# A change to a kernel

A Trainium2 kernel in raw Bass. Each change is traced through the code before it is run; then its result is given, and at the end why.

## The inputs

From the reference program:

~~~python
kernel_name = 'mk_flamingo_gated_d1_seqx_r8_4a3878'
~~~

The reference program's inputs, by name, type and shape:

~~~text
x: float32 [16, 128, 128]
ctx_1024: float32 [16, 128, 128]
g_xattn: float32 [1]
g_ffn: float32 [1]
L0_xattn_Wq: float32 [128, 128]
L0_xattn_bq: float32 [128]
L0_xattn_Wk: float32 [128, 128]
L0_xattn_bk: float32 [128]
L0_xattn_Wv: float32 [128, 128]
L0_xattn_bv: float32 [128]
L0_xattn_Wo: float32 [128, 128]
L0_xattn_bo: float32 [128]
L0_ffn_gate_w: float32 [128, 8]
L0_ffn_gate_b: float32 [8]
L0_ffn_w1: float32 [8, 128, 512]
L0_ffn_b1: float32 [8, 512]
L0_ffn_w2: float32 [8, 512, 128]
L0_ffn_b2: float32 [8, 128]
~~~

## The kernel

This version passes the check below. Parts that the changes do not touch are left out, as marked.

~~~python
import numpy as np
import concourse.bass as bass
from concourse import mybir
from contextlib import ExitStack
SEQS, QLEN, D = 16, 128, 128
HEADS, HD = 16, 8
EXPERTS, HID = 8, 512
TOKENS = SEQS * QLEN
P = 128
CHUNK = 4
CT = CHUNK * QLEN
CHUNKS = SEQS // CHUNK
PAIRS = HEADS // 2
TERMS = 6
STACK = 2 * TERMS * HD
NPART = 3
VW = HD + 1
HC = HID // P
CAP = TOKENS + P
TILES = TOKENS // P + EXPERTS - 1
RW = 2 * D + 1
WROW = HID + HC * D + HC
EPS = 1e-5
Q_TERM = [0, 0, 0, 1, 1, 2]
K_TERM = [0, 1, 2, 0, 1, 0]
def build(nc, io):
    fp32, bf16 = mybir.dt.float32, mybir.dt.bfloat16
    i32, u32 = mybir.dt.int32, mybir.dt.uint32
    ALU, ACT, AX = mybir.AluOpType, mybir.ActivationFunctionType, mybir.AxisListType
    ds = bass.ds
    parts_dram = {n: nc.dram_tensor(f"{n}_parts_dram", [2, NPART, HD * PAIRS, TOKENS], bf16, kind="Internal").ap()
                  for n in "kq"}
    rows_dram = nc.dram_tensor("rows_dram", [EXPERTS * CAP + P, RW], fp32, kind="Internal").ap()
    with ExitStack() as ctx:
        def sb(name, shape, dt=fp32):
            return ctx.enter_context(nc.sbuf_tensor(name, shape, dt))
        def sem(name):
            return ctx.enter_context(nc.semaphore(name))
# ... lines 39 to 43 left out
        gates = sb("gates", [P, 2])
        identb = sb("identb", [P, P], bf16)
        before = sb("before", [P, P], bf16)
        onesb = sb("onesb", [P, P], bf16)
        eights = sb("eights", [P, EXPERTS])
        region = sb("region", [P, EXPERTS])
        upto = sb("upto", [P, EXPERTS, EXPERTS])
        tiles_no = sb("tiles_no", [P, TILES])
        token_no = sb("token_no", [P, SEQS], i32)
        spare = sb("spare", [P, RW])
# ... lines 54 to 60 left out
        eps = sb("eps", [P, 1])
        xn = sb("xn", [P, CHUNK, D])
        xnT = sb("xnT", [P, CT])
        proj = {n: sb(f"{n}_proj", [P, CT]) for n in "kq"}
        rest = sb("rest", [P, CT])
        part = {n: sb(f"{n}_part", [P, NPART, CT], bf16) for n in "kq"}
        qst = sb("qst", [STACK + 2, PAIRS, 2, TOKENS], bf16)
        kst = sb("kst", [STACK + 2, PAIRS, TOKENS], bf16)
        vall = sb("vall", [P, SEQS, HEADS, VW])
        vcur = [sb(f"vcur{u}", [P, HEADS, VW]) for u in range(2)]
        smax = [sb(f"smax{u}", [P, HEADS]) for u in range(2)]
        nmax = [sb(f"nmax{u}", [P, 2, HEADS], bf16) for u in range(2)]
        nmaxT = [sb(f"nmaxT{u}", [2 * HEADS, P], bf16) for u in range(2)]
# ... lines 74 to 92 left out
        ntiles, ends, adjust = (sb(n, [P, EXPERTS]) for n in ("ntiles", "ends", "adjust"))
        tab8 = sb("tab8", [P, EXPERTS, EXPERTS])
        past = sb("past", [P, TILES, EXPERTS])
        past2 = sb("past2", [P, TILES, EXPERTS])
        tile_e, tile_r = sb("tile_e", [P, TILES]), sb("tile_r", [P, TILES])
        tab = sb("tab", [1, 2 * TILES + EXPERTS], i32)
        R = 3
        wexp = [sb(f"wexp{u}", [P, WROW]) for u in range(R)]
        b2x = [sb(f"b2x{u}", [P, D]) for u in range(R)]
        rows = [sb(f"rows{u}", [P, RW]) for u in range(R)]
        rowsT = [sb(f"rowsT{u}", [P, P]) for u in range(R)]
        hidT = [sb(f"hidT{u}", [P, HC, P]) for u in range(R)]
        yb = sb("yb", [P, D])
        result = [x[:, u, :] for u in range(R)]
        bank = [ctx.enter_context(nc.psum_tensor(f"bank{i}", [P, CT], fp32)) for i in range(8)]
        s_w = sem("weights_loaded")
        s_xin = sem("x_loaded")
        s_cin = sem("ctx_loaded")
        s_gates = sem("gates_ready")
        s_zero = sem("stack_zeroed")
# ... lines 113 to 128 left out
        s_s1 = sem("score_quarters_ready")
# ... lines 130 to 134 left out
        s_s2 = sem("shifted_quarters_ready")
# ... lines 136 to 156 left out
        s_rank = sem("ranks_ready")
        s_routed = sem("routed_rows_ready")
        s_scat = sem("routed_rows_scattered")
        s_tab = sem("tile_table_ready")
        s_pad = sem("pads_stored")
        s_tile = [sem(f"tile_loaded_{u}") for u in range(R)]
        s_tt = sem("rows_transposed")
        s_ttc = sem("rowsT_ready")
        s_up = sem("hidden_ready")
        s_ra = sem("relu_by_act")
        s_rv = sem("relu_by_dve")
        s_down = sem("expert_out_ready")
        s_yb = sem("biased_out_ready")
        s_res = sem("result_ready")
        s_out = [sem(f"result_stored_{u}") for u in range(R)]
        class Order:
            def __init__(self, eng):
                self.eng, self.n, self.base = eng, 0, 0
            def after(self, ins):
                self.n += 1
                ins.then_inc(s_chain, 1)
                self.eng.wait_ge(s_chain, self.base + self.n)
            def loop(self, i, length, since):
                self.base, self.n = since + i * length, 0
        def wait(eng, s, value):
            if not (isinstance(value, int) and value <= 0):
                eng.wait_ge(s, value)
        class Item:
            def __init__(self, n, lag, ring, i=None):
                if i is None:
                    self.no = n - lag
                    self.u, self.lap = self.no % ring, self.no // ring
                else:
                    k = n - lag
                    self.no, self.u, self.lap = ring * i + k, k % ring, i + k // ring
        def pipeline(eng, items, first, ring, one_step):
            def straight(n):
                one_step(lambda lag: Item(n, lag, ring) if 0 <= n - lag < items else None)
            for n in range(first):
                straight(n)
            with eng.Fori(0, (items - first) // ring) as i:
                for k in range(ring):
                    one_step(lambda lag: Item(first + k, lag, ring, i))
            for n in range(items, items + first):
                straight(n)
        LAG_MT, LAG_S2, LAG_PV, LAG_OUT = 1, 2, 3, 4
        LAG_UP, LAG_DOWN = 1, 2
        QUARTERS = 4
        def attention(eng, one_step):
            pipeline(eng, SEQS, LAG_OUT, 2, one_step)
        def experts(eng, one_step):
            pipeline(eng, TILES, LAG_DOWN + R, R, one_step)
        def tok(b):
            return ds(b * QLEN, QLEN)
        WEIGHTS = (("wq", wq), ("wk", wk), ("wv", wv), ("wo", wo), ("ident", ident), ("bq", bq), ("bk", bk),
                   ("identb", identb), ("before", before), ("gate_w", gate_w), ("eights", eights),
                   ("region", region), ("tiles_no", tiles_no), ("token_no", token_no), ("spare", spare))
        ROWS = (("bv", bv), ("bo", bo), ("gate_b", gate_b))
        ALL_W = 16 * (len(WEIGHTS) + 1 + len(ROWS) + 2)
        LOADS = 2 * (TERMS + 3)
        block = ctx.enter_context(nc.Block())
        @block.sync
        def _(sp):
            for c in range(CHUNKS):
                wait(sp, s_xin, 16 * c)
                sp.dma_start(x[:, CHUNK * c:CHUNK * (c + 1), :], io["x"][:, CHUNK * c:CHUNK * (c + 1), :]).then_inc(s_xin, 16)
                if c == 0:
                    for name, dst in WEIGHTS[:9]:
                        sp.dma_start(dst[:, :], io[name]).then_inc(s_w, 16)
            for c in range(CHUNKS):
                cols = ds(c * CT, CT)
                for n in "kq":
                    sp.wait_ge(s_part[n], c + 1)
                    for hp in range(2):
                        sp.dma_start(parts_dram[n][hp, :, :, cols].rearrange("s p t -> p s t"),
                                     part[n][64 * hp:64 * (hp + 1), :, :]).then_inc(s_store[n], 16)
                    sp.wait_ge(s_store[n], 32 * (c + 1))
                    if n == "q":
                        sp.wait_ge(s_zero, c + 1)
                    for hp in range(2):
                        src = parts_dram[n][hp].rearrange("s (d g) t -> (s d) g t", g=PAIRS)
                        row = hp * TERMS * HD
                        if n == "k":
                            for s0, parts in ((0, 3), (3, 2), (5, 1)):
                                sp.dma_start(kst[row + s0 * HD:row + (s0 + parts) * HD, :, cols],
                                             src[0:parts * HD, :, cols]).then_inc(s_stack, 16)
                        else:
                            for s, k in enumerate(Q_TERM):
                                sp.dma_start(qst[row + s * HD:row + (s + 1) * HD, :, hp, cols],
                                             src[k * HD:(k + 1) * HD, :, cols]).then_inc(s_stack, 16)
                sp.wait_ge(s_stack, 16 * LOADS * (c + 1))
                sp.sem_inc(s_seq, CHUNK)
            def one_step(item):
                if m := item(LAG_MT):
                    sp.wait_ge(s_mtc, m.no + 1)
                    sp.dma_start(qst[STACK:STACK + 2, :, :, tok(m.no)].rearrange("s g h t -> s (g h) t"),
                                 nmaxT[m.u][:, :]).then_inc(s_mrow[m.u], 16)
            attention(sp, one_step)
            sp.wait_ge(s_tab, 1)
            for e in range(EXPERTS):
                first = sp.value_load(tab[0:1, 2 * TILES + e:2 * TILES + e + 1], min_val=0, max_val=EXPERTS * CAP)
                sp.dma_start(rows_dram[ds(first, P), :], spare[:, :]).then_inc(s_pad, 16)
            sp.wait_ge(s_pad, 16 * EXPERTS)
            sp.wait_ge(s_spare, 16)
            sp.wait_ge(s_scat, 16 * SEQS)
            def load(item):
                if t := item(0):
                    e = sp.value_load(tab[0:1, ds(t.no, 1)], min_val=0, max_val=EXPERTS - 1)
                    first = sp.value_load(tab[0:1, ds(t.no + TILES, 1)], min_val=0, max_val=EXPERTS * CAP)
                    wait(sp, s_out[t.u], 16 * t.lap)
                    sp.dma_start(rows[t.u][:, :], rows_dram[ds(first, P), :]).then_inc(s_tile[t.u], 16)
                    sp.dma_start(wexp[t.u][:, :], io["wexp"][ds(e * P, P), :]).then_inc(s_tile[t.u], 16)
                    sp.dma_start(b2x[t.u][:, :], io["b2"][ds(e, 1), :].to_broadcast([P, D])).then_inc(s_tile[t.u], 16)
            experts(sp, load)
        @block.gpsimd
        def _(pool):
            u32z = qst[0:STACK, :, :, :].bitcast(u32)
            for c in range(CHUNKS):
                nc.gpsimd.memset(u32z[:, :, :, c * CT // 2:(c + 1) * CT // 2], 0).then_inc(s_zero, 1)
            pool.wait_ge(s_w, ALL_W)
            pool.dma_start(rows_dram[EXPERTS * CAP:EXPERTS * CAP + P, :], spare[:, :]).then_inc(s_spare, 16)
            for c in range(CHUNKS):
                pool.wait_ge(s_routed, c + 1)
                for t in range(CHUNK):
                    pool.indirect_dma_start(rows_dram, bass.IndirectOffsetOnAxis(ap=rowpos[:, t:t + 1], axis=0),
                                            routed[:, t, :], None).then_inc(s_scat, 16)
            for t in range(TILES):
                pool.wait_ge(s_res, t + 1)
                pool.indirect_dma_start(io["out"], bass.IndirectOffsetOnAxis(
                    ap=rows[t % R][:, 2 * D:RW].bitcast(u32), axis=0), result[t % R], None,
                    bounds_check=TOKENS - 1, oob_is_err=False).then_inc(s_out[t % R], 16)
            for u in range(R):
                pool.wait_ge(s_out[u], 16 * len(range(u, TILES, R)))
        @block.scalar
        def _(act):
            act.dma_start(ctxT[:, :], io["ctxT"]).then_inc(s_cin, 16)
            for name, dst in WEIGHTS[9:]:
                act.dma_start(dst[:, :], io[name]).then_inc(s_w, 16)
            act.dma_start(upto[:, :, :].rearrange("p a b -> p (a b)"), io["upto"]).then_inc(s_w, 16)
            for name, dst in ROWS:
                act.dma_start(dst[:, :], io[name].to_broadcast([P, dst.shape[1]])).then_inc(s_w, 16)
            for k, name in enumerate(("g_xattn", "g_ffn")):
                act.dma_start(gate_in[:, k:k + 1], io[name].to_broadcast([P, 1])).then_inc(s_w, 16)
            act.wait_ge(s_w, ALL_W)
            nc.scalar.activation(gates[:, :], gate_in[:, :], ACT.Tanh).then_inc(s_gates, 1)
            act.wait_ge(s_ones, 1)
            with act.Fori(0, CHUNKS) as c:
                act.wait_ge(s_var, c + 1)
                nc.scalar.activation(std[:, :], mv[:, :, 1], ACT.Sqrt, bias=eps[:, :]).then_inc(s_std, 1)
                act.wait_ge(s_xt, c + 1)
                act.wait_ge(s_proj["q"], c)
                nc.scalar.activation(xnT[:, :], bank[0][:, :], ACT.Copy).then_inc(s_xtc, 1)
                for n, b_, bias in (("k", 1, bk), ("q", 2, bq)):
                    act.wait_ge(s_proj[n], c + 1)
# ... lines 311 to 314 left out
            def one_step(item):
                if m := item(LAG_MT):
                    act.wait_ge(s_mt, m.no + 1)
                    wait(act, s_mrow[m.u], 16 * m.lap)
                    nc.scalar.activation(nmaxT[m.u][:, :], bank[6][0:2 * HEADS, 0:P // 2].bitcast(bf16), ACT.Copy)\
                      .then_inc(s_mtc, 1)
                for h in range(2):
                    if s := item(LAG_S2):
                        if h == 0:
                            wait(act, s_pv, s.no - 1)
                        for t in (2 * h, 2 * h + 1):
                            act.wait_ge(s_s2, QUARTERS * s.no + t + 1)
                            nc.scalar.activation(probs[s.u][:, 4 * t:4 * t + 4, :].rearrange("p h q -> p (h q)"),
                                                 bank[2 + t % 2][:, :], ACT.Exp, scale=HD ** -0.5).then_inc(s_exp, 1)
                    if h == 0 and (o := item(LAG_OUT)):
                        act.wait_ge(s_ht, o.no + 1)
                        wait(act, s_wo, o.no)
                        nc.scalar.activation(headsT[:, :], bank[6][:, 128:256], ACT.Copy).then_inc(s_htc, 1)
                if v := item(LAG_PV):
                    act.wait_ge(s_pv, v.no + 1)
                    wait(act, s_ott, v.no - 1)
                    nc.scalar.activation(oT[v.u][:, :], bank[4][:, :], ACT.Copy).then_inc(s_ot, 1)
            attention(act, one_step)
            act.wait_ge(s_var2, 1)
            nc.scalar.activation(std2[:, :], mv2[:, :, 1], ACT.Sqrt, bias=eps[:, :]).then_inc(s_std2, 1)
            with act.Fori(0, CHUNKS) as c:
                act.wait_ge(s_rxt, c + 1)
                act.wait_ge(s_gate, c)
                nc.scalar.activation(xnT[:, :], bank[0][:, :], ACT.Copy).then_inc(s_rxtc, 1)
                act.wait_ge(s_shift, c + 1)
                nc.scalar.activation(escore[:, :, :].rearrange("p t e -> p (t e)"),
                                     logit[:, :, :].rearrange("p t e -> p (t e)"), ACT.Exp).then_inc(s_gexp, 1)
            def expert_step(item):
                if t := item(0):
                    act.wait_ge(s_tt, t.no + 1)
                    wait(act, s_up, t.no - R + 1)
                    nc.scalar.activation(rowsT[t.u][:, :], bank[0][:, 0:P], ACT.Copy).then_inc(s_ttc, 1)
                if k := item(LAG_UP):
                    act.wait_ge(s_up, k.no + 1)
                    wait(act, s_down, k.no - R + 1)
                    for c in range(2):
                        bias = wexp[k.u][:, HID + HC * D + c:HID + HC * D + c + 1]
                        ins = nc.scalar.activation(hidT[k.u][:, c, :], bank[1 + k.u][:, c * P:(c + 1) * P], ACT.Relu,
                                                   bias=bias)
                    ins.then_inc(s_ra, 1)
            experts(act, expert_step)
        @block.vector
        def _(dve):
            order = Order(dve)
            V = nc.vector
# ... lines 365 to 372 left out
            L_PREP = 6
            for c in range(CHUNKS):
# ... lines 375 to 389 left out
                for n in "kq":
# ... lines 391 to 396 left out
                    order.after(V.tensor_copy(part[n][:, 1, :], rest[:, :]))
                    V.tensor_tensor(part[n][:, 2, :], rest[:, :], part[n][:, 1, :], ALU.subtract).then_inc(s_part[n], 1)
            assert order.n == L_PREP
            order.base, order.n = L_PREP * CHUNKS, 0
            dve.wait_ge(s_gates, 1)
            for c in range(CHUNKS):
                dve.wait_ge(s_v, c + 1)
                V.tensor_tensor(vall[:, CHUNK * c:CHUNK * (c + 1), :, 0:HD],
                                bank[4 + c][:, :].rearrange("p (b h d) -> p b h d", b=CHUNK, h=HEADS),
                                bv[:, :].rearrange("p (h d) -> p h d", h=HEADS).unsqueeze(1)
                                .to_broadcast([P, CHUNK, HEADS, HD]), ALU.add).then_inc(s_vc, 1)
            order.after(V.tensor_scalar(bo[:, :], bo[:, :], gates[:, 0:1], None, ALU.mult))
            order.after(V.tensor_tensor(x[:, :, :], x[:, :, :], bo[:, :].unsqueeze(1).to_broadcast([P, SEQS, D]), ALU.add))
            dve.wait_ge(s_vc, CHUNKS)
            V.memset(bank[4][:, :], 0.0).then_inc(s_vc, 1)
            def one_step(item):
                if v := item(LAG_PV):
                    wait(dve, s_pv, v.no - 1)
                    V.tensor_copy(vcur[v.u][:, :, :].rearrange("p h w -> p (h w)"),
                                  vall[:, ds(v.no, 1), :, :].rearrange("p b h w -> p (b h w)")).then_inc(s_vcur, 1)
                if o := item(LAG_OUT):
                    dve.wait_ge(s_ott, o.no + 1)
                    wide = bank[5][:, :].rearrange("p (h w) -> p h w", w=32)
                    V.reciprocal(rsum[:, :], wide[:, :, HD]).then_inc(s_rs, 1)
                    dve.wait_ge(s_rs, o.no + 1)
                    wait(dve, s_ht, o.no)
                    V.tensor_tensor(heads_out[:, :, :], wide[:, :, 0:HD],
                                    rsum[:, :].unsqueeze(2).to_broadcast([P, HEADS, HD]), ALU.mult).then_inc(s_norm, 1)
                for h in range(2):
                    if m := item(0):
                        for t in (2 * h, 2 * h + 1):
                            dve.wait_ge(s_s1, QUARTERS * m.no + t + 1)
                            V.reduce_max(smax[m.u][:, 4 * t:4 * t + 4],
                                         bank[t % 2][:, :].rearrange("p (h k) -> p h k", h=4), axis=AX.X).then_inc(s_mx, 1)
                    if h == 0 and o:
                        dve.wait_ge(s_wo, o.no + 1)
                        row = ds(o.no, 1)
                        V.scalar_tensor_tensor(out=x1[:, row, :].rearrange("p a d -> p (a d)"), in0=bank[7][:, 0:D],
                                               scalar=gates[:, 0:1], in1=x[:, row, :].rearrange("p a d -> p (a d)"),
                                               op0=ALU.mult, op1=ALU.add).then_inc(s_x1, 1)
                if m:
                    wait(dve, s_mt, m.no - 1)
                    dve.wait_ge(s_mx, QUARTERS * (m.no + 1))
                    V.tensor_scalar(nmax[m.u][:, 0, :], smax[m.u][:, :], -1.0, None, ALU.mult).then_inc(s_nh, 1)
                    dve.wait_ge(s_nh, m.no + 1)
                    V.scalar_tensor_tensor(out=nmax[m.u][:, 1, :], in0=smax[m.u][:, :], scalar=-1.0,
                                           in1=nmax[m.u][:, 0, :], op0=ALU.mult, op1=ALU.subtract).then_inc(s_nm, 1)
# ... lines 444 to 455 left out
            def wide4(a):
                return a[:, :].unsqueeze(2).to_broadcast(E8)
            def all4(a):
                return a[:, :].unsqueeze(1).to_broadcast(E8)
# ... lines 460 to 520 left out
            ET = [P, TILES, EXPERTS]
            order.after(V.tensor_scalar(adjust[:, :], ntiles[:, :], -float(P), float(CAP), ALU.mult, ALU.add))
            order.after(V.tensor_tensor(past[:, :, :], ends[:, :].unsqueeze(1).to_broadcast(ET),
                                        tiles_no[:, :].unsqueeze(2).to_broadcast(ET), ALU.is_le))
            order.after(V.reduce_sum(tile_e[:, :], past[:, :, :], axis=AX.X))
            order.after(V.tensor_tensor(past2[:, :, :], past[:, :, :], adjust[:, :].unsqueeze(1).to_broadcast(ET), ALU.mult))
            order.after(V.reduce_sum(tile_r[:, :], past2[:, :, :], axis=AX.X))
            order.after(V.scalar_tensor_tensor(out=tile_r[:, :], in0=tiles_no[:, :], scalar=float(P), in1=tile_r[:, :],
                                               op0=ALU.mult, op1=ALU.add))
            V.tensor_scalar(tab[:, 0:TILES], tile_e[0:1, :], float(EXPERTS - 1), None, ALU.min)
            V.tensor_scalar(tab[:, TILES:2 * TILES], tile_r[0:1, :], float(EXPERTS * CAP), None, ALU.min)
            V.tensor_tensor(tab[:, 2 * TILES:], region[0:1, :], count[0:1, :], ALU.add).then_inc(s_tab, 1)
            def expert_step(item):
                if k := item(LAG_UP):
                    dve.wait_ge(s_up, k.no + 1)
                    wait(dve, s_down, k.no - R + 1)
                    for c in range(2, HC):
                        bias = wexp[k.u][:, HID + HC * D + c:HID + HC * D + c + 1]
                        ins = V.tensor_scalar(hidT[k.u][:, c, :], bank[4 + k.u][:, (c - 2) * P:(c - 1) * P], bias, 0.0,
                                              ALU.add, ALU.max)
                    ins.then_inc(s_rv, 1)
                if d := item(LAG_DOWN):
                    dve.wait_ge(s_down, d.no + 1)
                    wait(dve, s_res, d.no)
                    V.tensor_tensor(yb[:, :], bank[7][:, 0:D], b2x[d.u][:, :], ALU.add).then_inc(s_yb, 1)
                    dve.wait_ge(s_yb, d.no + 1)
                    wait(dve, s_out[d.u], 16 * d.lap)
                    V.scalar_tensor_tensor(out=result[d.u], in0=yb[:, :], scalar=gates[:, 1:2],
                                           in1=rows[d.u][:, 0:D], op0=ALU.mult, op1=ALU.add).then_inc(s_res, 1)
            experts(dve, expert_step)
        @block.tensor
        def _(pe):
            M = nc.tensor.matmul
            pe.wait_ge(s_w, ALL_W)
# ... lines 555 to 561 left out
            with pe.Fori(0, CHUNKS) as c:
                pe.wait_ge(s_evac["k"], c)
                M(bank[1][:, :], wk[:, :], ctxT[:, ds(c * CT, CT)], start=True, stop=True).then_inc(s_proj["k"], 1)
                pe.wait_ge(s_xn, c + 1)
                for t in range(CHUNK):
# ... lines 567 to 569 left out
                pe.wait_ge(s_evac["q"], c)
                M(bank[2][:, :], wq[:, :], xnT[:, :], start=True, stop=True).then_inc(s_proj["q"], 1)
            pe.wait_ge(s_evac["q"], CHUNKS)
            pe.wait_ge(s_vc, CHUNKS + 1)
            def one_step(item):
                if m := item(LAG_MT):
                    pe.wait_ge(s_nm, m.no + 1)
                    wait(pe, s_htc, m.no - (LAG_OUT - LAG_MT))
                    wait(pe, s_mtc, m.no)
                    nc.tensor.transpose(bank[6][0:2 * HEADS, 0:P // 2].bitcast(bf16),
                                        nmax[m.u][:, :, :].rearrange("p s h -> p (s h)"), identb[:, :]).then_inc(s_mt, 1)
                s, o, q = item(LAG_S2), item(LAG_OUT), item(0)
                for h in range(2):
                    if s:
                        if h == 0:
                            pe.wait_ge(s_mrow[s.u], 16 * (s.lap + 1))
                        for t in (2 * h, 2 * h + 1):
                            wait(pe, s_exp, QUARTERS * s.no + t - 1)
                            for k in range(2):
                                g = 2 * t + k
                                ins = M(bank[2 + t % 2][:, 256 * k:256 * (k + 1)], kst[:, g, tok(s.no)],
                                        qst[:, g, :, tok(s.no)], start=True, stop=True)
                            ins.then_inc(s_s2, 1)
                    if o and h == 0:
                        pe.wait_ge(s_ot, o.no + 1)
                        wait(pe, s_norm, o.no)
                        for t in range(QUARTERS):
                            ins = nc.tensor.transpose(bank[5][:, t * P:(t + 1) * P], oT[o.u][:, t * P:(t + 1) * P], ident[:, :])
                        ins.then_inc(s_ott, 1)
                    if o and h == 1:
                        pe.wait_ge(s_htc, o.no + 1)
                        wait(pe, s_x1, o.no)
                        M(bank[7][:, 0:D], headsT[:, :], wo[:, :], start=True, stop=True).then_inc(s_wo, 1)
                    if q:
                        for t in (2 * h, 2 * h + 1):
                            if t == 0:
                                pe.wait_ge(s_seq, q.no + 1)
                            wait(pe, s_mx, QUARTERS * q.no + t - 1)
                            for k in range(4):
                                g, hp = 2 * t + k // 2, k % 2
                                ins = M(bank[t % 2][:, k * P:(k + 1) * P], qst[0:STACK, g, hp, tok(q.no)],
                                        kst[0:STACK, g, tok(q.no)], start=True, stop=True)
                            ins.then_inc(s_s1, 1)
                    if o and h == 0:
                        pe.wait_ge(s_norm, o.no + 1)
                        pe.wait_ge(s_mtc, o.no + LAG_OUT if not isinstance(o.no, int) else min(o.no + LAG_OUT, SEQS))
                        nc.tensor.transpose(bank[6][:, 128:256], heads_out[:, :, :].rearrange("p h d -> p (h d)"),
                                            ident[:, :]).then_inc(s_ht, 1)
                if v := item(LAG_PV):
                    pe.wait_ge(s_vcur, v.no + 1)
                    wait(pe, s_ot, v.no)
                    for t in range(QUARTERS):
                        pe.wait_ge(s_exp, QUARTERS * v.no + t + 1)
                        for j in range(4):
                            ins = M(bank[4][32 * j:32 * j + VW, t * P:(t + 1) * P], vcur[v.u][:, 4 * t + j, :],
                                    probs[v.u][:, 4 * t + j, :], start=True, stop=True)
                    ins.then_inc(s_pv, 1)
# ... lines 627 to 642 left out
                M(ranks, before[:, :], chosenb[:, :, :], start=True, stop=False)
                for t in range(CHUNK):
                    n = CHUNK - t
                    ins = M(ranks[:, t + 1:, :], onesb[:, :], chosenb[:, t:t + 1, :].to_broadcast([P, n, EXPERTS]),
                            start=False, stop=t == CHUNK - 1)
                ins.then_inc(s_rank, 1)
            def expert_step(item):
                if t := item(0):
                    pe.wait_ge(s_tile[t.u], 48 * (t.lap + 1))
                    wait(pe, s_ttc, t.no)
                    nc.tensor.transpose(bank[0][:, 0:P], rows[t.u][:, D:2 * D], ident[:, :]).then_inc(s_tt, 1)
                if k := item(LAG_UP):
                    pe.wait_ge(s_ttc, k.no + 1)
                    wait(pe, s_ra, k.no - R + 1)
                    wait(pe, s_rv, k.no - R + 1)
                    for c in range(HC):
                        out = bank[1 + k.u][:, c * P:(c + 1) * P] if c < 2 else bank[4 + k.u][:, (c - 2) * P:(c - 1) * P]
                        ins = M(out, wexp[k.u][:, c * P:(c + 1) * P], rowsT[k.u][:, :], start=True, stop=True)
                    ins.then_inc(s_up, 1)
                if d := item(LAG_DOWN):
                    pe.wait_ge(s_ra, d.no + 1)
                    pe.wait_ge(s_rv, d.no + 1)
                    wait(pe, s_yb, d.no)
                    for c in range(HC):
                        ins = M(bank[7][:, 0:D], hidT[d.u][:, c, :], wexp[d.u][:, HID + c * D:HID + (c + 1) * D],
                                start=c == 0, stop=c == HC - 1)
                    ins.then_inc(s_down, 1)
            experts(pe, expert_step)
def kernel(x, ctx_1024, g_xattn, g_ffn, L0_xattn_Wq, L0_xattn_bq, L0_xattn_Wk, L0_xattn_bk, L0_xattn_Wv, L0_xattn_bv,
           L0_xattn_Wo, L0_xattn_bo, L0_ffn_gate_w, L0_ffn_gate_b, L0_ffn_w1, L0_ffn_b1, L0_ffn_w2, L0_ffn_b2):
    import concourse.bacc as bacc
    from concourse.bass_utils import run_bass_kernel_spmd
    import ml_dtypes
    a = {k: np.asarray(v) for k, v in dict(
        x=x, ctx=ctx_1024, wq=L0_xattn_Wq, bq=L0_xattn_bq, wk=L0_xattn_Wk, bk=L0_xattn_bk, wv=L0_xattn_Wv,
        bv=L0_xattn_bv, wo=L0_xattn_Wo, bo=L0_xattn_bo, gw=L0_ffn_gate_w, gb=L0_ffn_gate_b, w1=L0_ffn_w1,
        b1=L0_ffn_b1, w2=L0_ffn_w2, b2=L0_ffn_b2, gx=g_xattn, gf=g_ffn).items()}
    def by_parity(w):
        return w.reshape(PAIRS, 2, HD, -1).transpose(1, 2, 0, 3).reshape(D, -1)
    f, e = np.float32, np.arange(EXPERTS)
    spare = np.zeros((P, RW), f)
    spare[:, 2 * D] = np.full(P, TOKENS, np.int32).view(f)
    arrays = {
        "x": a["x"].transpose(1, 0, 2), "ctxT": a["ctx"].transpose(2, 0, 1).reshape(D, TOKENS),
        "wq": by_parity(a["wq"]).T, "wk": by_parity(a["wk"]).T, "wv": a["wv"].T, "wo": a["wo"].T,
        "bq": by_parity(a["bq"]), "bk": by_parity(a["bk"]), "bv": a["bv"][None], "bo": a["bo"][None],
        "g_xattn": a["gx"][None], "g_ffn": a["gf"][None], "gate_w": a["gw"], "gate_b": a["gb"][None],
        "wexp": np.concatenate([a["w1"], a["w2"].reshape(EXPERTS, HC, P, D).transpose(0, 2, 1, 3).reshape(EXPERTS, P, HC * D),
                                a["b1"].reshape(EXPERTS, HC, P).transpose(0, 2, 1)], axis=2).reshape(EXPERTS * P, WROW),
        "b2": a["b2"],
        "ident": np.eye(P, dtype=f), "identb": np.eye(P, dtype=ml_dtypes.bfloat16),
        "before": np.triu(np.ones((P, P)), 1).astype(ml_dtypes.bfloat16),
        "eights": np.tile((EXPERTS - e).astype(f), (P, 1)), "region": np.tile((e * CAP).astype(f), (P, 1)),
        "upto": np.tile((e[None, :] <= e[:, None]).astype(f).reshape(1, -1), (P, 1)),
        "tiles_no": np.tile(np.arange(TILES, dtype=f), (P, 1)),
        "token_no": (np.arange(SEQS)[None, :] * P + np.arange(P)[:, None]).astype(np.int32),
        "spare": spare,
    }
    nc = bacc.Bacc("TRN2", target_bir_lowering=False, num_devices=1)
    io, feed = {}, {}
    for name, v in arrays.items():
        v = np.ascontiguousarray(v)
        feed[f"in_{name}"] = v
        io[name] = nc.dram_tensor(f"in_{name}", v.shape, mybir.dt.from_np(v.dtype), kind="ExternalInput").ap()
    io["out"] = nc.dram_tensor("out", [TOKENS, D], mybir.dt.float32, kind="ExternalOutput").ap()
    build(nc, io)
    r = run_bass_kernel_spmd(nc, [feed], core_ids=[0])
    return r.results[0]["out"].reshape(SEQS, QLEN, D)
~~~

## The check

Each version is built for the chip and then run in the instruction-level simulator with its race detector on. The run must end, and the outputs must be finite and agree with the reference within bounds. A version can fail by a data race, a semaphore race, a deadlock, NaN or inf, wrong values, a read of memory that it has not written, or a refusal by the build. The simulator fills memory that was never written with NaN and refuses most reads of bytes that still belong to an earlier tile.

## Change 1, to the kernel above

~~~diff
--- before.py
+++ after.py
@@ -64,7 +64,7 @@
         proj = {n: sb(f"{n}_proj", [P, CT]) for n in "kq"}
         rest = sb("rest", [P, CT])
         part = {n: sb(f"{n}_part", [P, NPART, CT], bf16) for n in "kq"}
-        qst = sb("qst", [STACK + 2, PAIRS, 2, TOKENS], bf16)
+        qst = sb("qst", [P, PAIRS, 2, TOKENS], bf16)
         kst = sb("kst", [STACK + 2, PAIRS, TOKENS], bf16)
         vall = sb("vall", [P, SEQS, HEADS, VW])
         vcur = [sb(f"vcur{u}", [P, HEADS, VW]) for u in range(2)]
@@ -96,14 +96,24 @@
         past2 = sb("past2", [P, TILES, EXPERTS])
         tile_e, tile_r = sb("tile_e", [P, TILES]), sb("tile_r", [P, TILES])
         tab = sb("tab", [1, 2 * TILES + EXPERTS], i32)
-        R = 3
-        wexp = [sb(f"wexp{u}", [P, WROW]) for u in range(R)]
-        b2x = [sb(f"b2x{u}", [P, D]) for u in range(R)]
-        rows = [sb(f"rows{u}", [P, RW]) for u in range(R)]
-        rowsT = [sb(f"rowsT{u}", [P, P]) for u in range(R)]
-        hidT = [sb(f"hidT{u}", [P, HC, P]) for u in range(R)]
-        yb = sb("yb", [P, D])
-        result = [x[:, u, :] for u in range(R)]
+        R = 5
+        space, used = qst[:, :, :, :].rearrange("p g h t -> p (g h t)").bitcast(fp32), [0]
+        def take(n):
+            used[0] += n
+            assert used[0] <= PAIRS * TOKENS
+            return space[:, used[0] - n:used[0]]
+        wexp = take(EXPERTS * WROW).rearrange("p (e w) -> p e w", e=EXPERTS)
+        w1cur = [take(HID + HC) for u in range(R)]
+        rows = [take(RW) for u in range(R)]
+        rowsT = [take(P) for u in range(R)]
+        hidT = [take(HC * P).rearrange("p (c t) -> p c t", c=HC) for u in range(R)]
+        result = [take(D) for u in range(R)]
+        tokens = [sb(f"tokens{u}", [P, 1], i32) for u in range(R)]
+        b2f, b2r = sb("b2f", [P, D]), sb("b2r", [P, D])
+        b2p = sb("b2p", [P, D], bf16)
+        b2m = sb("b2m", [P, D], bf16)
+        my_expert = sb("my_expert", [P, 1])
+        pick = sb("pick", [P, TILES], bf16)
         bank = [ctx.enter_context(nc.psum_tensor(f"bank{i}", [P, CT], fp32)) for i in range(8)]
         s_w = sem("weights_loaded")
         s_xin = sem("x_loaded")
@@ -160,13 +170,15 @@
         s_tab = sem("tile_table_ready")
         s_pad = sem("pads_stored")
         s_tile = [sem(f"tile_loaded_{u}") for u in range(R)]
+        s_wexp = sem("expert_weights_loaded")
+        s_w1 = sem("w1_in_place")
+        s_b2 = sem("b2_split")
         s_tt = sem("rows_transposed")
         s_ttc = sem("rowsT_ready")
         s_up = sem("hidden_ready")
         s_ra = sem("relu_by_act")
         s_rv = sem("relu_by_dve")
         s_down = sem("expert_out_ready")
-        s_yb = sem("biased_out_ready")
         s_res = sem("result_ready")
         s_out = [sem(f"result_stored_{u}") for u in range(R)]
         class Order:
@@ -185,10 +197,10 @@
             def __init__(self, n, lag, ring, i=None):
                 if i is None:
                     self.no = n - lag
-                    self.u, self.lap = self.no % ring, self.no // ring
+                    self.u, self.lap, self.no2 = self.no % ring, self.no // ring, self.no % 2
                 else:
                     k = n - lag
-                    self.no, self.u, self.lap = ring * i + k, k % ring, i + k // ring
+                    self.no, self.u, self.lap, self.no2 = ring * i + k, k % ring, i + k // ring, k % 2
         def pipeline(eng, items, first, ring, one_step):
             def straight(n):
                 one_step(lambda lag: Item(n, lag, ring) if 0 <= n - lag < items else None)
@@ -202,18 +214,24 @@
         LAG_MT, LAG_S2, LAG_PV, LAG_OUT = 1, 2, 3, 4
         LAG_UP, LAG_DOWN = 1, 2
         QUARTERS = 4
+        EXPERTS_FIRST = 8
+        assert (TILES - EXPERTS_FIRST) % R == 0 and EXPERTS_FIRST >= LAG_DOWN + R - 1
         def attention(eng, one_step):
             pipeline(eng, SEQS, LAG_OUT, 2, one_step)
         def experts(eng, one_step):
-            pipeline(eng, TILES, LAG_DOWN + R, R, one_step)
+            pipeline(eng, TILES, EXPERTS_FIRST, R, one_step)
         def tok(b):
             return ds(b * QLEN, QLEN)
         WEIGHTS = (("wq", wq), ("wk", wk), ("wv", wv), ("wo", wo), ("ident", ident), ("bq", bq), ("bk", bk),
                    ("identb", identb), ("before", before), ("gate_w", gate_w), ("eights", eights),
-                   ("region", region), ("tiles_no", tiles_no), ("token_no", token_no), ("spare", spare))
+                   ("region", region), ("b2f", b2f), ("my_expert", my_expert), ("tiles_no", tiles_no), ("token_no", token_no), ("spare", spare))
         ROWS = (("bv", bv), ("bo", bo), ("gate_b", gate_b))
         ALL_W = 16 * (len(WEIGHTS) + 1 + len(ROWS) + 2)
         LOADS = 2 * (TERMS + 3)
+        def pads(eng, parity):
+            for e in range(parity, EXPERTS, 2):
+                first = eng.value_load(tab[0:1, 2 * TILES + e:2 * TILES + e + 1], min_val=0, max_val=EXPERTS * CAP)
+                eng.dma_start(rows_dram[ds(first, P), :], spare[:, :]).then_inc(s_pad, 16)
         block = ctx.enter_context(nc.Block())
         @block.sync
         def _(sp):
@@ -252,21 +270,20 @@
                     sp.dma_start(qst[STACK:STACK + 2, :, :, tok(m.no)].rearrange("s g h t -> s (g h) t"),
                                  nmaxT[m.u][:, :]).then_inc(s_mrow[m.u], 16)
             attention(sp, one_step)
+            sp.wait_ge(s_s1, QUARTERS * SEQS)
+            sp.wait_ge(s_s2, QUARTERS * SEQS)
+            for e in range(EXPERTS):
+                sp.dma_start(wexp[:, e, :], io["wexp"][e * P:(e + 1) * P, :]).then_inc(s_wexp, 16)
             sp.wait_ge(s_tab, 1)
-            for e in range(EXPERTS):
-                first = sp.value_load(tab[0:1, 2 * TILES + e:2 * TILES + e + 1], min_val=0, max_val=EXPERTS * CAP)
-                sp.dma_start(rows_dram[ds(first, P), :], spare[:, :]).then_inc(s_pad, 16)
+            pads(sp, 0)
             sp.wait_ge(s_pad, 16 * EXPERTS)
             sp.wait_ge(s_spare, 16)
             sp.wait_ge(s_scat, 16 * SEQS)
             def load(item):
                 if t := item(0):
-                    e = sp.value_load(tab[0:1, ds(t.no, 1)], min_val=0, max_val=EXPERTS - 1)
                     first = sp.value_load(tab[0:1, ds(t.no + TILES, 1)], min_val=0, max_val=EXPERTS * CAP)
-                    wait(sp, s_out[t.u], 16 * t.lap)
-                    sp.dma_start(rows[t.u][:, :], rows_dram[ds(first, P), :]).then_inc(s_tile[t.u], 16)
-                    sp.dma_start(wexp[t.u][:, :], io["wexp"][ds(e * P, P), :]).then_inc(s_tile[t.u], 16)
-                    sp.dma_start(b2x[t.u][:, :], io["b2"][ds(e, 1), :].to_broadcast([P, D])).then_inc(s_tile[t.u], 16)
+                    wait(sp, s_res, t.no - R + 1)
+                    sp.dma_start(rows[t.u], rows_dram[ds(first, P), :]).then_inc(s_tile[t.u], 16)
             experts(sp, load)
         @block.gpsimd
         def _(pool):
@@ -283,7 +300,7 @@
             for t in range(TILES):
                 pool.wait_ge(s_res, t + 1)
                 pool.indirect_dma_start(io["out"], bass.IndirectOffsetOnAxis(
-                    ap=rows[t % R][:, 2 * D:RW].bitcast(u32), axis=0), result[t % R], None,
+                    ap=tokens[t % R][:, :].bitcast(u32), axis=0), result[t % R], None,
                     bounds_check=TOKENS - 1, oob_is_err=False).then_inc(s_out[t % R], 16)
             for u in range(R):
                 pool.wait_ge(s_out[u], 16 * len(range(u, TILES, R)))
@@ -344,18 +361,19 @@
                 act.wait_ge(s_shift, c + 1)
                 nc.scalar.activation(escore[:, :, :].rearrange("p t e -> p (t e)"),
                                      logit[:, :, :].rearrange("p t e -> p (t e)"), ACT.Exp).then_inc(s_gexp, 1)
+            act.wait_ge(s_tab, 1)
+            pads(act, 1)
             def expert_step(item):
                 if t := item(0):
                     act.wait_ge(s_tt, t.no + 1)
                     wait(act, s_up, t.no - R + 1)
-                    nc.scalar.activation(rowsT[t.u][:, :], bank[0][:, 0:P], ACT.Copy).then_inc(s_ttc, 1)
+                    nc.scalar.activation(rowsT[t.u], bank[0][:, 0:P], ACT.Copy).then_inc(s_ttc, 1)
                 if k := item(LAG_UP):
                     act.wait_ge(s_up, k.no + 1)
                     wait(act, s_down, k.no - R + 1)
                     for c in range(2):
-                        bias = wexp[k.u][:, HID + HC * D + c:HID + HC * D + c + 1]
-                        ins = nc.scalar.activation(hidT[k.u][:, c, :], bank[1 + k.u][:, c * P:(c + 1) * P], ACT.Relu,
-                                                   bias=bias)
+                        ins = nc.scalar.activation(hidT[k.u][:, c, :], bank[1 + k.no2][:, c * P:(c + 1) * P], ACT.Relu,
+                                                   bias=w1cur[k.u][:, HID + c:HID + c + 1])
                     ins.then_inc(s_ra, 1)
             experts(act, expert_step)
         @block.vector
@@ -409,6 +427,12 @@
             order.after(V.tensor_tensor(x[:, :, :], x[:, :, :], bo[:, :].unsqueeze(1).to_broadcast([P, SEQS, D]), ALU.add))
             dve.wait_ge(s_vc, CHUNKS)
             V.memset(bank[4][:, :], 0.0).then_inc(s_vc, 1)
+            parts3 = [slice(32 * k, 32 * k + EXPERTS) for k in range(NPART)]
+            order.after(V.tensor_copy(b2p[:, :], b2f[:, :]))
+            order.after(V.tensor_tensor(b2r[:, :], b2f[:, :], b2p[:, :], ALU.subtract))
+            order.after(V.tensor_copy(b2m[:, :], b2r[:, :]))
+            V.tensor_copy(b2p[parts3[1], :], b2m[parts3[1], :])
+            V.tensor_tensor(b2p[parts3[2], :], b2r[parts3[2], :], b2m[parts3[2], :], ALU.subtract).then_inc(s_b2, 1)
             def one_step(item):
                 if v := item(LAG_PV):
                     wait(dve, s_pv, v.no - 1)
@@ -527,25 +551,30 @@
             order.after(V.reduce_sum(tile_r[:, :], past2[:, :, :], axis=AX.X))
             order.after(V.scalar_tensor_tensor(out=tile_r[:, :], in0=tiles_no[:, :], scalar=float(P), in1=tile_r[:, :],
                                                op0=ALU.mult, op1=ALU.add))
+            order.after(V.tensor_scalar(tile_e[:, :], tile_e[:, :], float(EXPERTS - 1), None, ALU.min))
+            V.tensor_scalar(pick[:, :], tile_e[:, :], my_expert[:, :], None, ALU.is_equal)
             V.tensor_scalar(tab[:, 0:TILES], tile_e[0:1, :], float(EXPERTS - 1), None, ALU.min)
             V.tensor_scalar(tab[:, TILES:2 * TILES], tile_r[0:1, :], float(EXPERTS * CAP), None, ALU.min)
             V.tensor_tensor(tab[:, 2 * TILES:], region[0:1, :], count[0:1, :], ALU.add).then_inc(s_tab, 1)
+            dve.wait_ge(s_wexp, 16 * EXPERTS)
             def expert_step(item):
+                if t := item(0):
+                    e = dve.value_load(tab[0:1, ds(t.no, 1)], min_val=0, max_val=EXPERTS - 1)
+                    wait(dve, s_down, t.no - R + 1)
+                    wait(dve, s_rv, t.no - R + 1)
+                    V.tensor_copy(w1cur[t.u], wexp[:, ds(e, 1), HC * D:WROW].rearrange("p a w -> p (a w)")).then_inc(s_w1, 1)
                 if k := item(LAG_UP):
                     dve.wait_ge(s_up, k.no + 1)
-                    wait(dve, s_down, k.no - R + 1)
+                    dve.wait_ge(s_w1, k.no + 1)
                     for c in range(2, HC):
-                        bias = wexp[k.u][:, HID + HC * D + c:HID + HC * D + c + 1]
-                        ins = V.tensor_scalar(hidT[k.u][:, c, :], bank[4 + k.u][:, (c - 2) * P:(c - 1) * P], bias, 0.0,
-                                              ALU.add, ALU.max)
+                        ins = V.tensor_scalar(hidT[k.u][:, c, :], bank[3 + k.no2][:, (c - 2) * P:(c - 1) * P],
+                                              w1cur[k.u][:, HID + c:HID + c + 1], 0.0, ALU.add, ALU.max)
                     ins.then_inc(s_rv, 1)
                 if d := item(LAG_DOWN):
                     dve.wait_ge(s_down, d.no + 1)
-                    wait(dve, s_res, d.no)
-                    V.tensor_tensor(yb[:, :], bank[7][:, 0:D], b2x[d.u][:, :], ALU.add).then_inc(s_yb, 1)
-                    dve.wait_ge(s_yb, d.no + 1)
                     wait(dve, s_out[d.u], 16 * d.lap)
-                    V.scalar_tensor_tensor(out=result[d.u], in0=yb[:, :], scalar=gates[:, 1:2],
+                    V.tensor_copy(tokens[d.u][:, :], rows[d.u][:, 2 * D:RW].bitcast(i32))
+                    V.scalar_tensor_tensor(out=result[d.u], in0=bank[5 + d.no2][:, 0:D], scalar=gates[:, 1:2],
                                            in1=rows[d.u][:, 0:D], op0=ALU.mult, op1=ALU.add).then_inc(s_res, 1)
             experts(dve, expert_step)
         @block.tensor
@@ -646,26 +675,33 @@
                     ins = M(ranks[:, t + 1:, :], onesb[:, :], chosenb[:, t:t + 1, :].to_broadcast([P, n, EXPERTS]),
                             start=False, stop=t == CHUNK - 1)
                 ins.then_inc(s_rank, 1)
+            pe.wait_ge(s_tab, 1)
+            pe.wait_ge(s_wexp, 16 * EXPERTS)
+            pe.wait_ge(s_b2, 1)
             def expert_step(item):
                 if t := item(0):
-                    pe.wait_ge(s_tile[t.u], 48 * (t.lap + 1))
+                    pe.wait_ge(s_tile[t.u], 16 * (t.lap + 1))
                     wait(pe, s_ttc, t.no)
                     nc.tensor.transpose(bank[0][:, 0:P], rows[t.u][:, D:2 * D], ident[:, :]).then_inc(s_tt, 1)
                 if k := item(LAG_UP):
                     pe.wait_ge(s_ttc, k.no + 1)
-                    wait(pe, s_ra, k.no - R + 1)
-                    wait(pe, s_rv, k.no - R + 1)
+                    pe.wait_ge(s_w1, k.no + 1)
+                    wait(pe, s_ra, k.no - 1)
+                    wait(pe, s_rv, k.no - 1)
                     for c in range(HC):
-                        out = bank[1 + k.u][:, c * P:(c + 1) * P] if c < 2 else bank[4 + k.u][:, (c - 2) * P:(c - 1) * P]
-                        ins = M(out, wexp[k.u][:, c * P:(c + 1) * P], rowsT[k.u][:, :], start=True, stop=True)
+                        out = bank[(1 if c < 2 else 3) + k.no2][:, c % 2 * P:(c % 2 + 1) * P]
+                        ins = M(out, w1cur[k.u][:, c * P:(c + 1) * P], rowsT[k.u], start=True, stop=True)
                     ins.then_inc(s_up, 1)
                 if d := item(LAG_DOWN):
+                    e = pe.value_load(tab[0:1, ds(d.no, 1)], min_val=0, max_val=EXPERTS - 1)
+                    wait(pe, s_res, d.no - 1)
+                    out = bank[5 + d.no2][:, 0:D]
+                    M(out, pick[:, ds(d.no, 1)].to_broadcast([P, P]), b2p[:, :], start=True, stop=False)
                     pe.wait_ge(s_ra, d.no + 1)
                     pe.wait_ge(s_rv, d.no + 1)
-                    wait(pe, s_yb, d.no)
                     for c in range(HC):
-                        ins = M(bank[7][:, 0:D], hidT[d.u][:, c, :], wexp[d.u][:, HID + c * D:HID + (c + 1) * D],
-                                start=c == 0, stop=c == HC - 1)
+                        ins = M(out, hidT[d.u][:, c, :], wexp[:, ds(e, 1), c * D:(c + 1) * D].rearrange("p a d -> p (a d)"),
+                                start=False, stop=c == HC - 1)
                     ins.then_inc(s_down, 1)
             experts(pe, expert_step)
 def kernel(x, ctx_1024, g_xattn, g_ffn, L0_xattn_Wq, L0_xattn_bq, L0_xattn_Wk, L0_xattn_bk, L0_xattn_Wv, L0_xattn_bv,
@@ -682,14 +718,17 @@
     f, e = np.float32, np.arange(EXPERTS)
     spare = np.zeros((P, RW), f)
     spare[:, 2 * D] = np.full(P, TOKENS, np.int32).view(f)
+    b2f, mine = np.zeros((P, D), f), np.full((P, 1), -1, f)
+    for k in range(NPART):
+        b2f[32 * k:32 * k + EXPERTS], mine[32 * k:32 * k + EXPERTS, 0] = a["b2"], e
     arrays = {
         "x": a["x"].transpose(1, 0, 2), "ctxT": a["ctx"].transpose(2, 0, 1).reshape(D, TOKENS),
         "wq": by_parity(a["wq"]).T, "wk": by_parity(a["wk"]).T, "wv": a["wv"].T, "wo": a["wo"].T,
         "bq": by_parity(a["bq"]), "bk": by_parity(a["bk"]), "bv": a["bv"][None], "bo": a["bo"][None],
         "g_xattn": a["gx"][None], "g_ffn": a["gf"][None], "gate_w": a["gw"], "gate_b": a["gb"][None],
-        "wexp": np.concatenate([a["w1"], a["w2"].reshape(EXPERTS, HC, P, D).transpose(0, 2, 1, 3).reshape(EXPERTS, P, HC * D),
+        "wexp": np.concatenate([a["w2"].reshape(EXPERTS, HC, P, D).transpose(0, 2, 1, 3).reshape(EXPERTS, P, HC * D), a["w1"],
                                 a["b1"].reshape(EXPERTS, HC, P).transpose(0, 2, 1)], axis=2).reshape(EXPERTS * P, WROW),
-        "b2": a["b2"],
+        "b2f": b2f, "my_expert": mine,
         "ident": np.eye(P, dtype=f), "identb": np.eye(P, dtype=ml_dtypes.bfloat16),
         "before": np.triu(np.ones((P, P)), 1).astype(ml_dtypes.bfloat16),
         "eights": np.tile((EXPERTS - e).astype(f), (P, 1)), "region": np.tile((e * CAP).astype(f), (P, 1)),
~~~

### Trace

1. The hunks in order:
 - `qst` grows from 98 to 128 partitions.
 - R goes 3→5. `take` lays `wexp`, `w1cur`, `rows`, `rowsT`, `hidT` and `result` over `qst`. New tiles: `tokens`, `b2f`, `b2r`, `b2p`, `b2m`, `my_expert`, `pick`.
 - Semaphores `s_wexp`, `s_w1`, `s_b2` are added; `s_yb` goes.
 - `Item` gains `no2`. The expert pipeline starts its loop at `EXPERTS_FIRST = 8`.
 - WEIGHTS gains two entries; `pads` splits between SP and ACT.
 - SP loads all experts after attention, and rows alone per tile.
 - Pool scatters by `tokens`.
 - ACT and DVE use banks `1 + no2` and `3 + no2`. DVE splits b2, computes `pick`, and copies `w1cur`.
 - PE adds the bias by matmul and uses banks 1 to 6.
 - The host reorders `wexp` and builds `b2f`, `my_expert`.

2. Space. `qst` holds 8·2·2048 bf16 = 65536 bytes a partition, or 16384 fp32. The takes are 8·1028=8224, 5·516=2580, 5·257=1285, 5·128=640, 5·512=2560, 5·128=640, summing to 15929. That is under the assert. A partition's cost for `qst` is unchanged, and the three old 1028-word expert buffers leave.

3. Does anything still use `qst` when the overlay is written? SP waits `s_s1` ≥ 64 and `s_s2` ≥ 64, so all score matmuls are finished. PE waited on `s_mrow` before the shifted matmuls, so the row DMAs landed too. DVE and PE wait `s_wexp` ≥ 128, which all eight loads must supply; ACT's first overlay write follows `s_tt` from PE. The overlay is closed by those waits.

4. Weights. `WEIGHTS[:9]` still ends at `before`; `b2f` and `my_expert` go out on ACT, and `ALL_W` uses the length. DVE reaches the b2 split after `s_gates`, which ACT raises after `ALL_W`. The split puts high, middle and low parts at partitions 0, 32 and 64, zeros elsewhere. `order.after` separates the first three dependent operations, and the last two write disjoint rows. `pick` is zero off those rows because `mine` is -1. The three parts sum to the bias row. Whether a left-out loop base accounts for three more `order` counts is not printed.

5. Pads: SP issues e=0,2,4,6 and ACT e=1,3,5,7. SP waits `s_pad` ≥ 128, which only all eight meet. Each target lies inside its own region of CAP rows. ACT waits `s_tab` first. No cycle appears: `s_tab` needs ACT only up to its last `s_gexp`.

6. Ring buffers with R=5. `rows` for tile t waits `s_res` ≥ t-4, so tile t-5 is done, its token copy included. `w1cur` waits `s_down` and `s_rv` ≥ t-4. `hidT` on DVE lost its `s_down` wait, but step n already waited n-4 for item 0, more than the n-5 needed; at n=23 the needed 18 was reached with t=22. `tokens` and `result` wait `s_out`. These hold.

7. DVE reads the table: `e = dve.value_load(tab[0:1, ds(t.no, 1)], ...)`. The writer is DVE itself, two or three instructions earlier, ending in `.then_inc(s_tab, 1)`. Between them stands only `dve.wait_ge(s_wexp, 16 * EXPERTS)`. Does that imply `s_tab`? SP issues the `wexp` loads before its own `sp.wait_ge(s_tab, 1)`, so no. PE and ACT do wait on `s_tab`; DVE does not. The Trainium skill, on VectorE, states that the drain does not make a same-engine read after write safe without a semaphore. The load is sequencer work, so this read is unordered on the printed lines. Whether `value_load` adds its own drain is not printed.

8. Bank parity. In the straight part `no2 = self.no % 2`. In the loop `no = ring*i + k` but `no2 = k % 2`. With ring 5 the parity of `no` is that of i+k, so the two differ for odd i. Loop trips: TILES = 23, so 15/5 = 3 laps, n = 8..12. For LAG_UP, k runs 7..11.
 - i=0: items 7..11, `no2` 1,0,1,0,1.
 - i=1: items 12..16, `no2` 1,0,1,0,1.
 - i=2: items 17..21, again 1,0,1,0,1.
 Item 6 before the loop has 0, so entry is fine; item 22 after it has 0, fine. Items 11 and 12 both take banks 2 and 4, as do 16 and 17.

9. Is item 12 held back from item 11's banks? PE does `wait(pe, s_ra, k.no - 1)` and the same for `s_rv`: ≥ 11, meaning items 0..10 have been read. Item 11's relu is not covered. Other waits before that matmul: `s_ttc` ≥ 13 comes from ACT's step 12, where the copy for tile 12 precedes the relu of item 11. `s_w1` ≥ 13 comes from DVE's step 12, where the copy for tile 12 precedes item 11's relu as well. PE's previous down matmul, item 10, waited `s_ra` and `s_rv` ≥ 11 only. So PE may write banks 2 and 4 while ACT and DVE read them.

10. Down banks in the same way: k runs 6..10, items 10 and 11 both have `no2` 0, bank 5. `wait(pe, s_res, d.no - 1)` gives ≥ 10, leaving item 10 unread by DVE. The bias matmul with `start=True` is issued before the `s_ra` wait, and nothing else orders it.

11. Weighing. Values stay in step because producer and consumer share `no2`, and no wait counts by `no2`, so no deadlock follows. Two faults stand: the unwaited table load on DVE, met first, and the parity slip at each lap boundary, which leaves PSUM accesses by PE, ACT and DVE unordered. Both are data races; the second does not depend on how `value_load` is built. The forecast is a data race.

Verdict before the run: it fails with a data race (chance of passing: 4 in 100).

### Result

The version was refused by the build.

~~~text
AssertionError: matmul contraction dimension (K) mismatch: lhsT has 98, rhs has 128
  line 220, in attention: pipeline(eng, SEQS, LAG_OUT, 2, one_step)
  line 208, in pipeline: straight(n)
  line 206, in straight: one_step(lambda lag: Item(n, lag, ring) if 0 <= n - lag < items else None)
  line 619, in one_step: ins = M(bank[2 + t % 2][:, 256 * k:256 * (k + 1)], kst[:, g, tok(s.no)],
~~~

## Trying a fix

The message compares `kst[:, g, tok(s.no)]`, still 98 partitions (`STACK + 2`), with `qst[:, g, :, tok(s.no)]`, now 128. The diff line giving `qst` a first dimension of `P` set this off: the colon in the shifted score matmul follows that size. The overlay needs all 128, so the operand must be cut to `0:STACK + 2`; widening `kst` would feed unwritten rows. The other printed score operands are already cut. Two faults that the refusal hid are mended too. Step 7: DVE reads `tab` without waiting on `s_tab`. Steps 8 to 10: with `R = 5`, `k % 2` repeats a bank at each lap boundary. Four slots make `ring * i` even; six would take 17470 of 16384 words. `EXPERTS_FIRST` becomes 7, leaving 16 steps, four laps.

~~~diff
--- before.py
+++ after.py
@@ -97,5 +97,5 @@
         tile_e, tile_r = sb("tile_e", [P, TILES]), sb("tile_r", [P, TILES])
         tab = sb("tab", [1, 2 * TILES + EXPERTS], i32)
-        R = 5
+        R = 4
         space, used = qst[:, :, :, :].rearrange("p g h t -> p (g h t)").bitcast(fp32), [0]
         def take(n):
@@ -215,5 +215,5 @@
         LAG_UP, LAG_DOWN = 1, 2
         QUARTERS = 4
-        EXPERTS_FIRST = 8
+        EXPERTS_FIRST = 7
         assert (TILES - EXPERTS_FIRST) % R == 0 and EXPERTS_FIRST >= LAG_DOWN + R - 1
         def attention(eng, one_step):
@@ -557,4 +557,5 @@
             V.tensor_scalar(tab[:, TILES:2 * TILES], tile_r[0:1, :], float(EXPERTS * CAP), None, ALU.min)
             V.tensor_tensor(tab[:, 2 * TILES:], region[0:1, :], count[0:1, :], ALU.add).then_inc(s_tab, 1)
+            dve.wait_ge(s_tab, 1)
             dve.wait_ge(s_wexp, 16 * EXPERTS)
             def expert_step(item):
@@ -618,5 +619,5 @@
                                 g = 2 * t + k
                                 ins = M(bank[2 + t % 2][:, 256 * k:256 * (k + 1)], kst[:, g, tok(s.no)],
-                                        qst[:, g, :, tok(s.no)], start=True, stop=True)
+                                        qst[0:STACK + 2, g, :, tok(s.no)], start=True, stop=True)
                             ins.then_inc(s_s2, 1)
                     if o and h == 0:
~~~

Both operands now cover 98 partitions. `no2` alternates across laps, so the waits for `no - 1` protect both bank pairs, and the table load follows its writer. With four slots, DVE's `hidT` needs `s_down` at n-4 or more and step n waits for n-3; at n=23 both sides are 19. Space falls to 14388 words. The remaining risks are the never yet built expert matmuls on PE, the mixed bias group and the left-out order bases. A pass is likelier than not. Chance of passing: 77 in 100.

The patched version passed the check.

The run confirms that the patched version builds and passes as a whole; it was not run on a chip. The operand slice cures the refusal. The added `s_tab` wait and the smaller ring were never tested alone, so neither hunk is proven necessary. The patch gives up the fifth ring slot, which the change had added. The assert beside `EXPERTS_FIRST` could also require an even `R`, since it would still accept an odd one.

## Why change 1 failed

The rule that decides the case is the builder's check that both matmul operands have the same partition count, since that axis is the contraction in `lhsT.T @ rhs`; the definition of the product is in the Trainium skill's TensorE page. Before the change, the full colons were safe because `qst` and `kst` were both declared with `STACK + 2`.

On a chip. The build refuses this version, so no program exists and nothing reaches a chip.

The trace in hindsight. The gap is in steps 2 and 3. Step 2 took the widening of `qst` as a space question only, and step 3 asked when its old readers finish, not whether they still fit. Both declarations and the shifted-score matmul are printed, so the mismatch could be read off them. Step 11 therefore forecasts the wrong kind of failure: the build stops before any program exists in which a race could be found.

Step 6 is right for `w1cur` and `hidT`, its clause on n=23 included. At n=23 the item is 22, which needs `s_down` ≥ 18, and step 22 waited for exactly 18 for tile 22.

Step 7's missing DVE wait was never run without its remedy. The patched version adds `dve.wait_ge(s_tab, 1)`; its pass does not show whether `value_load` would have been safe alone.

The parity slip of steps 8 to 10 was not run either. It follows from `no2 = k % 2` with a ring of 5. The patched version has R = 4, where `ring * i` is even and `no2` equals the parity of `no`, so it does not have that fault.

To carry over. When a tensor's partition count is changed so that its space can be reused, check every untouched instruction that takes it with a full `:` on that axis, above all matmuls, whose two operands must have the same count there.
